# A change to a kernel

A Trainium2 kernel in raw Bass for eight cores. Each change is traced through the code before it is run; then its result is given, and at the end why.

## The inputs

From the reference program:

~~~python
kernel_name = 'mk_recurrent_d1_jaxref_1024_2ee045'
def setup_inputs(seed: int = 0):
    np.random.seed(seed)
    _w = jnp.asarray
    def _L0_attn_setup():
        import jax, jax.numpy as jnp
        import numpy as np
        import math
        H = 16
        N_EMBD = 1024
        EPS = 1e-05
        key = jax.random.key(seed)
        ks = jax.random.split(key, 6)
        B, T, C = (2, 2048, 1024)
        x = jax.random.normal(ks[0], (B, T, C), dtype=jnp.float32)
        s = 0.02
        Wq = jax.random.normal(ks[1], (C, N_EMBD), dtype=jnp.float32) * s
        Wk = jax.random.normal(ks[2], (C, N_EMBD), dtype=jnp.float32) * s
        Wv = jax.random.normal(ks[3], (C, N_EMBD), dtype=jnp.float32) * s
        Wo = jax.random.normal(ks[4], (N_EMBD, C), dtype=jnp.float32) * s
        return {'x': x, 'Wq': Wq, 'bq': jnp.zeros((N_EMBD,), jnp.float32), 'Wk': Wk, 'bk': jnp.zeros((N_EMBD,), jnp.float32), 'Wv': Wv, 'bv': jnp.zeros((N_EMBD,), jnp.float32), 'Wo': Wo, 'bo': jnp.zeros((C,), jnp.float32), 'gamma': jnp.ones((C,), jnp.float32), 'beta': jnp.zeros((C,), jnp.float32)}
    _L0_attn_in = _L0_attn_setup()
    def _L0_ffn_setup():
        import jax, jax.numpy as jnp
        import numpy as np
        DIM = 1024
        HIDDEN = 3072
        SCALE = 1.0 / 127.0
        def _dequant(w_int, dtype):
            return w_int.astype(dtype) * jnp.asarray(SCALE, dtype)
        key = jax.random.key(seed)
        k_x, k_g, k_u, k_d = jax.random.split(key, 4)
        x = jax.random.normal(k_x, (4, 2048, DIM), dtype=jnp.float32)
        w_gate = jax.random.randint(k_g, (HIDDEN, DIM), -127, 128, dtype=jnp.int32)
        w_up = jax.random.randint(k_u, (HIDDEN, DIM), -127, 128, dtype=jnp.int32)
        w_down = jax.random.randint(k_d, (DIM, HIDDEN), -127, 128, dtype=jnp.int32)
        return {'x': x, 'w_gate': w_gate, 'w_up': w_up, 'w_down': w_down}
    _L0_ffn_in = _L0_ffn_setup()
    _d = {
        "L0_attn_x": _L0_attn_in["x"],
        "L0_attn_Wq": _L0_attn_in["Wq"],
        "L0_attn_bq": _L0_attn_in["bq"],
        "L0_attn_Wk": _L0_attn_in["Wk"],
        "L0_attn_bk": _L0_attn_in["bk"],
        "L0_attn_Wv": _L0_attn_in["Wv"],
        "L0_attn_bv": _L0_attn_in["bv"],
        "L0_attn_Wo": _L0_attn_in["Wo"],
        "L0_attn_bo": _L0_attn_in["bo"],
        "L0_attn_gamma": _L0_attn_in["gamma"],
        "L0_attn_beta": _L0_attn_in["beta"],
        "L0_ffn_w_gate": _L0_ffn_in["w_gate"],
        "L0_ffn_w_up": _L0_ffn_in["w_up"],
        "L0_ffn_w_down": _L0_ffn_in["w_down"],
    }
    _x0 = _d["L0_attn_x"]
    _d["L0_attn_x"] = jax.random.normal(jax.random.fold_in(jax.random.key(seed), 1), (16, 2048, 1024), dtype=_x0.dtype)
    del _x0
    return _d
~~~

## The kernel

This version passes the check below. Parts that the changes do not touch are left out, as marked.

~~~python
import numpy as np
import ml_dtypes
from contextlib import ExitStack
import concourse.bass as bass
import concourse.mybir as mybir
from concourse.bass_utils import run_bass_kernel_spmd
F32 = mybir.dt.float32
BF16 = mybir.dt.bfloat16
I32 = mybir.dt.int32
AF = mybir.ActivationFunctionType
AL = mybir.AluOpType
AX = mybir.AxisListType
NB = 2
T = 2048
D = 1024
HID = 3072
NHC = 24
NHG = 8
def A(t, off, dims):
    return bass.AP(t, off, [list(d) for d in dims])
def build_program():
    nc = bass.Bass("TRN2", target_bir_lowering=False)
    x_in = nc.dram_tensor("x", [NB, T, D], F32, kind="ExternalInput")
# ... lines 24 to 31 stand in the diff
    heads_in = nc.dram_tensor("heads", [128, 128], BF16, kind="ExternalInput")
    pick_in = nc.dram_tensor("pick", [128, 2], F32, kind="ExternalInput")
    idf_in = nc.dram_tensor("identf", [128, 128], F32, kind="ExternalInput")
    y_out = nc.dram_tensor("y", [NB, T, D], F32, kind="ExternalOutput")
    scr_gu = nc.dram_tensor("scr_gu", [NHC, 128, 2048], BF16)
    scr_wd = nc.dram_tensor("scr_wd", [NHC // 2, 128, 2048], BF16)
    scr_wo = nc.dram_tensor("scr_wo", [2, 128, 8, D], BF16)
    scr_o = nc.dram_tensor("scr_o", [2, NB, D, T], BF16)
    ctx = ExitStack()
    def SB(n, s, d):
        return ctx.enter_context(nc.sbuf_tensor(n, s, d))
    def PS(n, s, d):
        return ctx.enter_context(nc.psum_tensor(n, s, d))
    def sem(n):
        return ctx.enter_context(nc.semaphore(n))
    MEM = SB("mem", [128, 204 * 256], F32)
    tri_s = SB("tri_s", [128, 128], F32)
    idf_s = SB("idf_s", [128, 128], F32)
    one_f = SB("one_f", [128, 128], F32)
# ... lines 51 to 57 stand in the diff
        o = int(kb * 256)
        return MEM[:, o:o + n]
    def b16(kb, n):
        o = int(kb * 256)
        return MEM[:, o:o + n // 2].bitcast(BF16)
    XN = b16(0, 16 * T)
    xn4 = XN.rearrange("p (h dc t) -> p h dc t", h=2, dc=8)
    def xn(part, dc, lo, n):
        o = (part * 8 + dc) * T + lo
        return XN[:, o:o + n]
    xt = [f32(128 + 4 * i, 1024) for i in range(3)]
    xnt = [f32(140 + 4 * i, 1024) for i in range(2)]
    st6 = [tiny[:, 0:12], tiny[:, 12:24]]
    mv = [tiny[:, 24:26], tiny[:, 26:28]]
    lnv = [tiny[:, 28:29], tiny[:, 29:30]]
    rs = [tiny[:, 30:31], tiny[:, 31:32]]
# ... lines 74 to 93 stand in the diff
    PK = tiny[:, 54:56]
    NEGM = [tiny[:, 56:58], tiny[:, 58:60]]
    AVB, SUMB, PJ = pb[4], pb[5], [pb[6], pb[7]]
# ... lines 97 to 102 left out
    vecs = [gamb, betb, bob]
# ... lines 104 to 114 left out
    wgu = [b16(184, 2048), b16(188, 2048), b16(152, 2048), b16(156, 2048)]
    wdt = [b16(192, 2048), b16(196, 2048)]
    ld_const = sem("ld_const")
    v_const = sem("v_const")
    ld_x = [sem("ld_x%d" % i) for i in range(3)]
    v_bn = sem("v_bn")
    v_mv = sem("v_mv")
    a_ln = sem("a_ln")
    a_rs = sem("a_rs")
    v_xn = sem("v_xn")
# ... lines 125 to 138 stand in the diff
    t_n = sem("t_n")
    v_rd = sem("v_rd")
    v_x = sem("v_x")
    t_x = sem("t_x")
# ... lines 143 to 149 stand in the diff
    t_av = sem("t_av")
    a_fl = sem("a_fl")
# ... lines 152 to 158 stand in the diff
    ld_ot = [sem("ld_ot0"), sem("ld_ot1")]
    t_op = sem("t_op")
    v_oe = sem("v_oe")
# ... lines 162 to 181 left out
    STEPS = [(qb, a) for qb in range(4) for a in range(0, 4 * qb + 4, 2)]
    ND = len(STEPS)
    PER_B = ND * NHG
    def tiles(d):
        qb, a = STEPS[d]
        out = []
        for st in (a, a + 1):
            lo = max(qb * 512, st * 128)
            for hh in range(2):
                out.append((st, hh, lo, qb * 512 + 512 - lo))
        return out
    def diag(d):
        qb, a = STEPS[d]
        return a >= 4 * qb
    def fill(pair, b, first):
# ... lines 197 to 202 left out
        if vload:
            seq += [(0, ("W", "v", vset, 0)), (0, ("W", "v", vset, 1))]
# ... lines 205 to 207 left out
        elif k < 6:
            groups += [("v", vset, 4 * (k % 2) + i) for i in range(4)]
        n = 0
        for gi, g in enumerate(groups):
            total = 48 if g[0] == "v" else 24
            cost = 0.5 if g[0] == "v" else 1.0
            for m in range(total):
                seq.append((cost, ("F", g, m, m + 1, m + 1 == total)))
                if m == total // 2 and 1 <= gi <= 8:
                    seq.append((0, ("N", pair, gi - 1)))
                if m == total // 2 and gi == 9:
                    seq.append((0, ("X", pair)))
            if gi == 3 and pair + 1 < NHG:
                seq.append((0, ("W", "k", pair + 1, 0)))
            if gi == 7:
                if pair + 1 < NHG:
                    seq.append((0, ("W", "q", pair + 1, 0)))
        if len(groups) == 8:
            seq += [(1e-3, ("N", pair, 7)), (1e-3, ("X", pair))]
        return seq
    def joined(events):
        out = []
        for e in events:
            if e[0] == "F" and out and out[-1][0] == "F" and out[-1][1] == e[1] and out[-1][3] == e[2]:
                out[-1] = ("F", e[1], out[-1][2], e[3], e[4])
            else:
                out.append(e)
        return out
    def attention_order(b):
# ... lines 237 to 242 stand in the diff
        def flush():
# ... lines 244 to 254 stand in the diff
                seq = [(0, ("W", "o", k, 0))] + seq
            mm = [s for s in seq if s[0] != 1e-3]
            tail = [s[1] for s in seq if s[0] == 1e-3]
# ... lines 258 to 269 stand in the diff
                    spent += mm[at][0]
                    part.append(mm[at][1])
                    at += 1
                for e in joined(part):
# ... lines 274 to 287 stand in the diff
    NW = [len(w) for w in WITEMS]
    def w_source(e):
        if e[1] == "o":
            return A(wo_in, e[2] * D, [[8 * D, 128], [1, D]])
        if e[1] == "v":
            return A(wv_in, (e[2] * 2 + e[3]) * 131072, [[1024, 128], [1, 1024]])
        return A(wqk_in, ({"q": 0, "k": 1}[e[1]] * NHG + e[2]) * 131072, [[1024, 128], [1, 1024]])
    kq_done, v_done = [], []
    g = 0
    for b in range(NB):
        at = {}
        for e in ORDER[b]:
            if e[0] == "F" and e[4]:
                g += 1
                at[e[1]] = g
        kq_done.append([at[("q", k, 3)] for k in range(NHG)])
        v_done.append([at[("v", k // 2, 7)] for k in range(NHG)])
    LASTD = [max(d for d in range(ND) if STEPS[d][0] == qb) for qb in range(4)]
    DIAGS = sum(diag(d) for d in range(ND))
    def mk_done(J):
        return 4 * (J // ND * DIAGS + sum(diag(d) for d in range(J % ND)))
    with nc.Block() as block:
        @block.sync
        def _(e):
            for dst, src in ((tri_s, tri_in), (heads_s, heads_in), (pick_s, pick_in),
                             (idf_s, idf_in), (bqk_s, bqk_in)):
                e.dma_start(out=dst[:, :], in_=src[:, :]).then_inc(ld_const, 16)
            iw = 0
            for b in range(NB):
                if b:
                    e.wait_ge(v_o2, b * 16)
# ... lines 319 to 325 stand in the diff
                    if tt >= 3:
# ... lines 327 to 357 stand in the diff
                    if ev[0] == "E2":
                        k, qb = ev[1], ev[2]
# ... lines 360 to 366 stand in the diff
                e.wait_ge(st_o[0], (b + 1) * 16 * 32)
                e.wait_ge(st_o[1], (b + 1) * 16 * 32)
                e.wait_ge(t_av, (b + 1) * PER_B)
                e.wait_ge(st_wo, 8 * 32)
                for i in range(3):
                    e.dma_start(out=vecs[i], in_=A(vec_in, i * D, [[0, 128], [1, D]])).then_inc(ld_vec, 16)
                for p in range(2):
                    e.dma_start(out=wosl[p], in_=A(scr_wo, p * D * D,
                                                   [[8 * D, 128], [1, 8 * D]])).then_inc(ld_wo, 16)
                for tt in range(16):
# ... lines 377 to 379 left out
                    for p in range(2):
                        e.dma_start(out=ofm[p][s].rearrange("p (dc j) -> p dc j", dc=8),
                                    in_=A(scr_o, (p * NB + b) * D * T + tt * 128,
                                          [[T, 128], [128 * T, 8], [1, 128]])).then_inc(ld_ot[s], 16)
                e.wait_ge(v_s, (b + 1) * 16)
                if b == 0:
                    e.wait_ge(cast_w, 16 * 9)
                for tb in range(8):
                    for hc in range(NHC):
# ... lines 389 to 392 left out
                        e.dma_start(out=wgu[s], in_=A(scr_gu, hc * 128 * 2048,
                                                      [[2048, 128], [1, 2048]])).then_inc(ld_gu[s], 16)
                    for h2 in range(NHC // 2):
# ... lines 396 to 399 left out
                        elif n >= 2:
                            e.wait_ge(t_dl, (b * 8 + tb) * 4)
                        e.dma_start(out=wdt[s], in_=A(scr_wd, h2 * 128 * 2048,
                                                      [[2048, 128], [1, 2048]])).then_inc(ld_wd[s], 16)
                    for s in range(2):
                        tt = tb * 2 + s
                        n = b * 16 + tt
                        if n >= 2:
                            e.wait_ge(v_o2, n - 1)
                        e.dma_start(out=xt2[s], in_=A(x_in, (b * T + tt * 128) * D,
# ... lines 410 to 466 stand in the diff
            e.wait_ge(v_const, 4)
            r = 0
            nn = 0
            J = 0
            q = 0
            iw = 0
            need_rd = [0, 0]
            need_neg = [0, 0]
            w_at = {"k": 0, "q": 0, "v": 0, "o": 0}
            for b in range(NB):
                for tt in range(16):
                    n = b * 16 + tt
                    e.wait_ge(v_xn, n + 1)
                    for g in range(2):
# ... lines 481 to 485 left out
                        for j in range(4):
                            dc = g * 4 + j
                            ins = e.transpose(pb[m % 6][:, j * 128:(j + 1) * 128],
# ... lines 489 to 491 left out
                for ev in ORDER[b]:
                    if ev[0] == "W":
                        iw += 1
                        w_at[ev[1]] = iw
                    elif ev[0] == "F":
# ... lines 497 to 505 stand in the diff
                            half, mm = divmod(m, 24)
                            wp, xp = ((0, 0), (0, 1), (1, 0))[mm // 8]
                            dc = mm % 8
                            if kind == "v":
                                ins = e.matmul(bank[:, half * 256:half * 256 + 256],
                                               xn(xp, dc, (2 * i + half) * 128, 128),
                                               WS["v"][wp][:, dc * 256:dc * 256 + 256],
                                               start=(mm == 0), stop=(mm == 23))
                            else:
                                ins = e.matmul(bank[:, 0:512], WS[kind][wp][:, dc * 128:dc * 128 + 128],
                                               xn(xp, dc, i * 512, 512), start=(mm == 0), stop=(mm == 23))
                        if last:
                            ins.then_inc(t_pj, 1)
                            r += 1
# ... lines 520 to 525 stand in the diff
                        need_rd[x] = nn
# ... lines 527 to 533 stand in the diff
                        need_neg[x] = nx
                    elif ev[0] == "S":
                        _, k, d = ev
                        (K0, K1), (Q0, Q1) = KQ[k % 2]
                        if d == 0:
                            e.wait_ge(v_pl, kq_done[b][k])
                        for t0 in (0, 2):
                            if J:
                                e.wait_ge(a_ex, 4 * (J - 1) + t0 + 2)
                            for i, (kx, qx) in enumerate(((K0, Q0), (K0, Q1), (K1, Q0))):
                                for t in (t0, t0 + 1):
                                    st, hh, lo, N = tiles(d)[t]
                                    rr = slice(hh * 64, hh * 64 + 64)
                                    ins = e.matmul(pb[t][:, 0:N], kx[rr, st * 128:st * 128 + 128],
                                                   qx[rr, lo:lo + N], start=(i == 0), stop=(i == 2),
                                                   tile_position=(hh * 64, 0))
                                    if i == 2:
                                        ins.then_inc(t_sc, 1)
                        J += 1
                    elif ev[0] == "AV":
                        _, k, d = ev
                        ja = b * PER_B + k * ND + d
                        qb, a = STEPS[d]
                        Vh, Vl = V[(k // 2) % 2]
                        last = d + 1 == ND or STEPS[d + 1][0] != qb
                        if a == 0:
# ... lines 560 to 562 left out
                            e.wait_ge(v_pl, v_done[b][k])
                        for t0 in (0, 2):
                            e.wait_ge(v_pp, 4 * ja + t0 + 2)
                            for i in range(5):
                                for t in (t0, t0 + 1):
                                    st, hh, lo, N = tiles(d)[t]
# ... lines 569 to 578 left out
                        ins.then_inc(t_av, 1)
# ... lines 580 to 599 left out
                for tb in range(8):
                    t0 = tb * 256
                    for hc in range(NHC):
# ... lines 603 to 605 left out
                        for gu in range(2):
# ... lines 607 to 613 left out
                            for xp in range(2):
                                for dc in range(8):
                                    ins = e.matmul(pb[2 * gu + s][:, 0:256],
                                                   wgu[n % 4][:, (gu * 8 + dc) * 128:(gu * 8 + dc + 1) * 128],
                                                   xn(xp, dc, t0, 256), start=(xp == 0 and dc == 0),
# ... lines 619 to 623 left out
                    for hc in range(NHC):
# ... lines 625 to 628 left out
                        for t2 in range(2):
                            for oh in range(2):
                                for p in range(2):
                                    ins = e.matmul(pb[t2 * 2 + oh][:, 0:512],
# ... lines 633 to 641 left out
        def _(e):
            e.wait_ge(v_const, 4)
            J = 0
# ... lines 645 to 650 stand in the diff
                        n = b * 16 + i
                        e.wait_ge(v_mv, n + 1)
                        if n >= 2:
                            e.wait_ge(v_xn, n - 1)
                        e.activation(lnv[n % 2], mv[n % 2][:, 1:2], AF.Ln, bias=EPS).then_inc(a_ln, 1)
                        e.wait_ge(a_ln, n + 1)
                        e.activation(rs[n % 2], lnv[n % 2], AF.Exp, scale=-0.5).then_inc(a_rs, 1)
                    if i >= 2:
                        tt = i - 2
                        for g in range(2):
                            m = tt * 2 + g
                            e.wait_ge(t_tr, b * 32 + m + 1)
                            e.activation(xn4[:, 0, g * 4:g * 4 + 4, tt * 128:(tt + 1) * 128],
# ... lines 664 to 702 stand in the diff
                        e.wait_ge(t_av, b * PER_B + ev[1] * ND + LASTD[ev[2]] + 1)
                        if q:
                            e.wait_ge(a_li, q)
# ... lines 706 to 709 left out
                        e.activation(LI[q % 2], LN, AF.Exp, scale=-1.0).then_inc(a_li, 1)
                        q += 1
                    elif ev[0] == "E2":
                        n = b * 32 + ev[1] * 4 + ev[2]
# ... lines 714 to 720 stand in the diff
                    if b or tt:
                        e.wait_ge(a_sqc, b * 16 + tt)
                    e.activation(sqc, s_tile(tt), AF.Square,
# ... lines 724 to 727 left out
                e.activation(rc16, rc16, AF.Exp, scale=-0.5).then_inc(a_rsc, 1)
                e.wait_ge(v_s, (b + 1) * 16)
                e.wait_ge(t_op, (b + 1) * 32)
                for tb in range(8):
                    for hc in range(NHC):
# ... lines 733 to 737 left out
                        e.activation(sil[s], pb[s][:, 0:256], AF.Silu, scale=1.0 / 127.0).then_inc(a_sil, 1)
# ... lines 739 to 741 left out
                        e.activation(hact[0][:, hc * 256:(hc + 1) * 256], hfl[s], AF.Copy).then_inc(a_hh, 1)
                    for t2 in range(2):
                        tt = tb * 2 + t2
                        n = b * 16 + tt
                        for h in range(2):
# ... lines 747 to 749 left out
                            e.activation(gt[:, h * 512:(h + 1) * 512], pb[t2 * 2 + h][:, 0:512], AF.Silu,
                                         scale=1.0 / 127.0).then_inc(a_g, 1)
                        e.wait_ge(v_o2, n + 1)
                        e.dma_start(out=A(y_out, (b * T + tt * 128) * D, [[D, 128], [1, D]]),
# ... lines 754 to 757 left out
        def _(e):
# ... lines 759 to 761 left out
            e.memset(NEGM[0], 0.0).then_inc(v_const, 1)
            e.wait_ge(ld_const, 80)
            J = 0
# ... lines 765 to 770 stand in the diff
                    if i < 16:
                        n = b * 16 + i
                        e.wait_ge(ld_x[n % 3], 16 * (n // 3 + 1))
                        for g in range(2):
                            if n >= 2:
                                e.wait_ge(v_mv, n - 1)
                            e.bn_stats(st6[n % 2][:, 6 * g:6 * g + 6],
                                       xt[n % 3][:, g * 512:(g + 1) * 512]).then_inc(v_bn, 1)
# ... lines 779 to 782 left out
                    if 1 <= i <= 16:
# ... lines 784 to 787 left out
                        e.tensor_scalar(xnt[n % 2], xt[n % 3], mv[n % 2][:, 0:1], rs[n % 2],
                                        AL.subtract, AL.mult).then_inc(v_xn, 1)
                    if i >= 2:
                        tt = i - 2
                        for g in range(2):
                            m = tt * 2 + g
                            e.wait_ge(a_hi, b * 32 + m + 1)
# ... lines 795 to 826 stand in the diff
                        x = (r - 1) % 2
                        e.wait_ge(t_n, nn + 1)
                        nx = b * NHG + pair
                        if i == 0 and nx:
                            e.wait_ge(v_x, 4 * nx)
                        e.reduce_max(KM[0][:, i:i + 1], PJ[x][:, 0:512], axis=AX.X).then_inc(v_rd, 1)
                        nn += 1
                        if i == 7:
                            e.wait_ge(v_rd, nn)
                            if nx:
                                e.wait_ge(t_x, nx)
                            e.reduce_max(MX, KM[0].rearrange("p (w c) -> p w c", w=2), axis=AX.X).then_inc(v_x, 1)
# ... lines 839 to 845 stand in the diff
                        nx = b * NHG + ev[1]
                        x = (r - 1) % 2
                        e.wait_ge(t_x, nx + 1)
                        if nx >= 2:
                            e.wait_ge(a_ex, 4 * ND * (nx - 1))
# ... lines 851 to 879 stand in the diff
                    e.wait_ge(t_op, b * 32 + n + 1)
                    e.tensor_add(s_tile(tt)[:, oh * 512:(oh + 1) * 512], pb[n % 4][:, 0:512],
                                 bob[:, oh * 512:(oh + 1) * 512]).then_inc(v_oe, 1)
                e.wait_ge(v_oe, 32 * (b + 1))
                for tt in range(16):
                    e.reduce_sum(suc[:, tt:tt + 1], s_tile(tt), axis=AX.X).then_inc(v_sumc, 1)
# ... lines 886 to 891 left out
                e.scalar_tensor_tensor(m2c, ssqc, 1.0 / 1024.0, m2c, AL.mult, AL.subtract).then_inc(v_stc, 1)
# ... lines 893 to 895 left out
                for tt in range(16):
                    a = s_tile(tt)
                    e.tensor_scalar(a, a, negmuc[:, tt:tt + 1], rc16[:, tt:tt + 1],
                                    AL.add, AL.mult).then_inc(v_n2, 1)
# ... lines 900 to 904 left out
                for tb in range(8):
                    for hc in range(NHC):
# ... lines 907 to 913 left out
                        e.scalar_tensor_tensor(hfl[s], pb[2 + s][:, 0:256], 1.0 / 127.0, sil[s],
                                               AL.mult, AL.mult).then_inc(v_h, 1)
# ... lines 916 to 936 left out
def kernel(L0_attn_x, L0_attn_Wq, L0_attn_bq, L0_attn_Wk, L0_attn_bk,
           L0_attn_Wv, L0_attn_bv, L0_attn_Wo, L0_attn_bo,
           L0_attn_gamma, L0_attn_beta,
           L0_ffn_w_gate, L0_ffn_w_up, L0_ffn_w_down):
    f32 = np.float32
    x = np.ascontiguousarray(np.asarray(L0_attn_x, dtype=f32))
    tri = np.triu(np.ones((128, 128), dtype=f32))
    heads = np.zeros((128, 128), dtype=f32)
    heads[0:64, 0:64] = 1.0
    heads[64:128, 64:128] = 1.0
    pick = np.zeros((128, 2), dtype=f32)
    pick[0, 0] = 1.0
    pick[64, 1] = 1.0
    def by_pair(w):
        return np.asarray(w, dtype=f32).reshape(8, 128, NHG, 128).transpose(2, 1, 0, 3)
    wqk = np.ascontiguousarray(np.stack([by_pair(w) for w in (L0_attn_Wq, L0_attn_Wk)]))
# ... lines 953 to 962 stand in the diff
    wgu = np.ascontiguousarray(np.stack([by_chunk(L0_ffn_w_gate), by_chunk(L0_ffn_w_up)], axis=2)
# ... lines 964 to 970 stand in the diff
        m = dict(base)
        m["x"] = np.ascontiguousarray(x[2 * c:2 * c + 2])
        in_maps.append(m)
    nc = _get_nc()
    res = run_bass_kernel_spmd(nc, in_maps, core_ids=list(range(8)))
    out = np.concatenate([r["y"].reshape(2, T, D) for r in res.results], axis=0)
    return out.astype(np.float32)
~~~

## The check

Each version is built for the chip and then run in the instruction-level simulator with its race detector on. The run must end, and the outputs must be finite and agree with the reference within bounds. A version can fail by a data race, a semaphore race, a deadlock, NaN or inf, wrong values, a read of memory that it has not written, or a refusal by the build. The simulator fills memory that was never written with NaN and refuses most reads of bytes that still belong to an earlier tile.

## Change 1, to the kernel above

~~~diff
--- before.py
+++ after.py
@@ -24,8 +24,8 @@
     wqk_in = nc.dram_tensor("wqk", [2, NHG, 128, 8, 128], F32, kind="ExternalInput")
     wv_in = nc.dram_tensor("wv", [NHG // 2, 2, 128, 4, 256], F32, kind="ExternalInput")
     wo_in = nc.dram_tensor("wo", [128, 8, D], F32, kind="ExternalInput")
-    bqk_in = nc.dram_tensor("bqk", [128, 16], F32, kind="ExternalInput")
-    vec_in = nc.dram_tensor("vecs", [4, D], F32, kind="ExternalInput")
+    bqk_in = nc.dram_tensor("bqkv", [128, 24], F32, kind="ExternalInput")
+    vec_in = nc.dram_tensor("vecs", [3, D], F32, kind="ExternalInput")
     wgu_in = nc.dram_tensor("wgu", [NHC, 128, 2 * 8 * 128], I32, kind="ExternalInput")
     wd_in = nc.dram_tensor("wd", [NHC // 2, 128, 2 * D], I32, kind="ExternalInput")
     tri_in = nc.dram_tensor("tri", [128, 128], F32, kind="ExternalInput")
@@ -51,7 +51,7 @@
     heads_s = SB("heads_s", [128, 128], BF16)
     one_b = SB("one_b", [128, 64], BF16)
     pick_s = SB("pick_s", [128, 2], F32)
-    bqk_s = SB("bqk_s", [128, 16], F32)
+    bqk_s = SB("bqk_s", [128, 24], F32)
     tiny = SB("tiny", [128, 64], F32)
     pb = [PS("pb%d" % i, [128, 512], F32) for i in range(8)]
     def f32(kb, n):
@@ -74,20 +74,18 @@
     EPS = tiny[:, 32:33]
     KQ = [[[b16(64 + 16 * s + 8 * w + 4 * p, T) for p in range(2)] for w in range(2)] for s in range(2)]
     V = [[b16(96 + 16 * s + 8 * p, 4096) for p in range(2)] for s in range(2)]
-    PT = [f32(128 + 2 * i, 512) for i in range(4)]
+    PT = [[f32(128 + 2 * i, 512) for i in range(4)], [f32(kb, 512) for kb in (176, 178, 196, 198)]]
     PH = [[b16(136 + 4 * s + i, 512) for i in range(4)] for s in range(2)]
     PL = [[b16(144 + 4 * s + i, 512) for i in range(4)] for s in range(2)]
     WS = {"k": [b16(152, 1024), b16(154, 1024)], "q": [b16(156, 1024), b16(158, 1024)],
           "v": [b16(160, 2048), b16(164, 2048)], "o": [b16(200, 1024), b16(202, 1024)]}
     WST = [f32(168, 1024), f32(172, 1024)]
-    EV = [f32(176, 512), f32(178, 512)]
     SQ = [b16(180, 512), b16(181, 512)]
     LN = f32(182, 512)
     LI = [f32(184, 512), f32(186, 512)]
     O32 = [f32(188, 512), f32(190, 512)]
     OH = [b16(192, 512), b16(193, 512)]
     OL = [b16(194, 512), b16(195, 512)]
-    BV = f32(196, 1024)
     KM = [tiny[:, 34:42], tiny[:, 42:50]]
     MX = tiny[:, 50:52]
     COL = tiny[:, 52:53]
@@ -125,14 +123,12 @@
     t_tr = sem("t_tr")
     a_hi = sem("a_hi")
     v_lo = sem("v_lo")
-    ld_bv = sem("ld_bv")
     cast_w = sem("cast_w")
     ld_w = [sem("ld_w0"), sem("ld_w1")]
-    p_wh = sem("p_wh")
-    p_w = sem("p_w")
+    a_wh = sem("a_wh")
+    v_w = sem("v_w")
     st_wo = sem("st_wo")
     t_pj = sem("t_pj")
-    v_pe = sem("v_pe")
     a_sq = sem("a_sq")
     a_ev = sem("a_ev")
     v_pl = sem("v_pl")
@@ -143,7 +139,7 @@
     v_neg = sem("v_neg")
     t_sc = sem("t_sc")
     a_ex = sem("a_ex")
-    p_mk = sem("p_mk")
+    v_mk = sem("v_mk")
     a_ph = sem("a_ph")
     v_ph = sem("v_ph")
     v_pp = sem("v_pp")
@@ -152,7 +148,7 @@
     a_li = sem("a_li")
     v_ml = sem("v_ml")
     a_oh = sem("a_oh")
-    p_ol = sem("p_ol")
+    v_ol = sem("v_ol")
     st_o = [sem("st_o0"), sem("st_o1")]
     ld_vec = sem("ld_vec")
     ld_wo = sem("ld_wo")
@@ -237,6 +233,8 @@
         ev = []
         late = []
         def put(e):
+            if e[0] == "F" and e[4]:
+                flush()
             ev.append(e)
             if e[0] == "F" and e[4]:
                 late.append(("G", e[1]))
@@ -244,11 +242,12 @@
             ev.extend(late)
             late.clear()
         for e in joined([e for _, e in fill(0, b, True)]):
-            if e[0] == "F" and e[4] and len(late):
+            if e[0] == "N":
                 flush()
             put(e)
         flush()
         ev.append(("S", 0, 0))
+        ends = []
         for k in range(NHG):
             seq = fill(k + 1, b, False) if k + 1 < NHG else []
             if b == 0:
@@ -258,12 +257,13 @@
             total = sum(c for c, _ in mm)
             at = 0
             spent = 0.0
-            last = ND - 4
+            last = ND - 5 if tail else ND - 4
             for d in range(ND):
                 j = k * ND + d + 1
                 if j < PER_B:
                     ev.append(("S", j // ND, j % ND))
-                    flush()
+                ev.extend(ends)
+                ends.clear()
                 part = []
                 goal = total * (d + 1) / (last + 1)
                 while at < len(mm) and (spent < goal - 1e-9 or d >= last):
@@ -274,14 +274,14 @@
                     if e[0] == "N":
                         flush()
                     put(e)
-                if tail and d >= ND - 3:
-                    flush()
+                flush()
+                if tail and d in (ND - 4, ND - 2):
                     ev.append(tail.pop(0))
                 ev.append(("AV", k, d))
                 if d + 1 == ND or STEPS[d + 1][0] != STEPS[d][0]:
                     ev.append(("E", k, STEPS[d][0]))
-                    late.append(("E2", k, STEPS[d][0]))
-        flush()
+                    ends.append(("E2", k, STEPS[d][0]))
+        ev.extend(ends)
         return ev
     ORDER = [attention_order(b) for b in range(NB)]
     WITEMS = [[e for e in ORDER[b] if e[0] == "W"] for b in range(NB)]
@@ -319,7 +319,6 @@
                     e.wait_ge(t_dl, b * 32)
                     e.wait_ge(st_y[0], 128 * b)
                     e.wait_ge(st_y[1], 128 * b)
-                e.dma_start(out=BV, in_=A(vec_in, 3 * D, [[0, 128], [1, D]])).then_inc(ld_bv, 16)
                 nload = 0
                 for tt in range(16):
                     n = b * 16 + tt
@@ -327,31 +326,22 @@
                         e.wait_ge(v_xn, n - 2)
                     e.dma_start(out=xt[n % 3], in_=A(x_in, (b * T + tt * 128) * D,
                                                      [[D, 128], [1, D]])).then_inc(ld_x[n % 3], 16)
-                    if tt >= 2 and nload < 6:
-                        if iw >= 2:
-                            e.wait_ge(p_w, iw - 1)
+                    if tt in (2, 3):
                         e.dma_start(out=WST[iw % 2], in_=w_source(WITEMS[b][nload])).then_inc(ld_w[iw % 2], 16)
                         iw += 1
                         nload += 1
-                        if nload == 4:
-                            break
-                for tt in range(tt + 1, 16):
-                    n = b * 16 + tt
-                    e.wait_ge(v_xn, n - 2)
-                    e.dma_start(out=xt[n % 3], in_=A(x_in, (b * T + tt * 128) * D,
-                                                     [[D, 128], [1, D]])).then_inc(ld_x[n % 3], 16)
                 q = b * 32
                 wo_n = 0
                 for ev in ORDER[b]:
                     if ev[0] == "W":
                         ahead = 2 + WITEMS[b].index(ev)
                     if ev[0] == "W" and nload < NW[b] and nload <= ahead:
-                        e.wait_ge(p_w, iw - 1)
+                        e.wait_ge(v_w, iw - 1)
                         e.dma_start(out=WST[iw % 2], in_=w_source(WITEMS[b][nload])).then_inc(ld_w[iw % 2], 16)
                         iw += 1
                         nload += 1
                     if ev[0] == "W" and ev[1] == "o":
-                        e.wait_ge(p_w, sum(NW[:b]) + WITEMS[b].index(ev) + 1)
+                        e.wait_ge(v_w, sum(NW[:b]) + WITEMS[b].index(ev) + 1)
                         for p in range(2):
                             e.dma_start(out=A(scr_wo, p * D * D + ev[2] * D, [[8 * D, 128], [1, D]]),
                                         in_=WS["o"][p]).then_inc(st_wo, 16)
@@ -360,7 +350,7 @@
                         e.wait_ge(a_oh, q + 1)
                         e.dma_start(out=A(scr_o, (b * D + k * 128) * T + qb * 512, [[T, 128], [1, 512]]),
                                     in_=OH[q % 2]).then_inc(st_o[q % 2], 16)
-                        e.wait_ge(p_ol, q + 1)
+                        e.wait_ge(v_ol, q + 1)
                         e.dma_start(out=A(scr_o, ((NB + b) * D + k * 128) * T + qb * 512, [[T, 128], [1, 512]]),
                                     in_=OL[q % 2]).then_inc(st_o[q % 2], 16)
                         q += 1
@@ -410,57 +400,20 @@
                                                       [[D, 128], [1, D]])).then_inc(ld_x2[s], 16)
         @block.gpsimd
         def _(e):
-            iw = 0
-            q = 0
-            J = 0
-            mk = 0
-            wo_n = 0
             ncast = 0
-            pj = 0
-            e.wait_ge(ld_const, 80)
-            for b in range(NB):
-                for ev in ORDER[b]:
-                    if ev[0] == "W":
-                        hi, lo = WS[ev[1]]
-                        if ev[1] == "v":
-                            hi, lo = [t[:, ev[3] * 1024:ev[3] * 1024 + 1024] for t in (hi, lo)]
-                        e.wait_ge(ld_w[iw % 2], 16 * (iw // 2 + 1))
-                        if ev[1] == "o":
-                            e.wait_ge(st_wo, 32 * wo_n)
-                            wo_n += 1
-                        else:
-                            e.wait_ge(t_pj, pj)
-                        e.tensor_copy(hi, WST[iw % 2]).then_inc(p_wh, 1)
-                        e.wait_ge(p_wh, iw + 1)
-                        e.tensor_sub(lo, WST[iw % 2], hi).then_inc(p_w, 1)
-                        iw += 1
-                    elif ev[0] == "F" and ev[4]:
-                        pj += 1
-                    elif ev[0] == "S":
-                        d = ev[2]
-                        if diag(d):
-                            for t in range(4):
-                                e.wait_ge(a_ex, 4 * J + t + 1)
-                                e.tensor_tensor(PT[t][:, 0:128], PT[t][:, 0:128], tri_s[:, :],
-                                                AL.mult).then_inc(p_mk, 1)
-                        if b == 0 and d == 4 and ncast < 9:
-                            for _ in range(2 if ncast < 8 else 1):
-                                i = ncast
-                                if i < 6:
-                                    e.dma_start(out=A(scr_gu, i * 4 * 262144, [[2048, 512], [1, 2048]]),
-                                                in_=A(wgu_in, i * 4 * 262144, [[2048, 512], [1, 2048]])).then_inc(cast_w, 16)
-                                else:
-                                    i -= 6
-                                    e.dma_start(out=A(scr_wd, i * 4 * 262144, [[2048, 512], [1, 2048]]),
-                                                in_=A(wd_in, i * 4 * 262144, [[2048, 512], [1, 2048]])).then_inc(cast_w, 16)
-                                ncast += 1
-                        J += 1
-                    elif ev[0] == "E2":
-                        e.wait_ge(a_oh, q + 1)
-                        if q >= 2:
-                            e.wait_ge(st_o[q % 2], 32 * (q // 2))
-                        e.tensor_sub(OL[q % 2], O32[q % 2], OH[q % 2]).then_inc(p_ol, 1)
-                        q += 1
+            for ev in ORDER[0]:
+                if ev[0] == "S" and ev[2] == 4:
+                    e.wait_ge(a_ex, 4 * (ev[1] * ND + ev[2]) + 4)
+                    for _ in range(2 if ncast < 8 else 1):
+                        i = ncast
+                        if i < 6:
+                            e.dma_start(out=A(scr_gu, i * 4 * 262144, [[2048, 512], [1, 2048]]),
+                                        in_=A(wgu_in, i * 4 * 262144, [[2048, 512], [1, 2048]])).then_inc(cast_w, 16)
+                        elif i < 9:
+                            i -= 6
+                            e.dma_start(out=A(scr_wd, i * 4 * 262144, [[2048, 512], [1, 2048]]),
+                                        in_=A(wd_in, i * 4 * 262144, [[2048, 512], [1, 2048]])).then_inc(cast_w, 16)
+                        ncast += 1
         @block.tensor
         def _(e):
             e.wait_ge(ld_const, 80)
@@ -497,9 +450,10 @@
                         _, (kind, idx, i), m0, m1, last = ev
                         bank = PJ[r % 2]
                         if m0 == 0:
-                            e.wait_ge(p_w, w_at[kind])
+                            e.wait_ge(v_w, w_at[kind])
                             if r >= 2:
-                                e.wait_ge(v_pe, r - 1)
+                                e.wait_ge(a_ev, r - 1)
+                                e.wait_ge(v_pl, r - 1)
                             e.wait_ge(v_rd, need_rd[r % 2])
                             e.wait_ge(v_neg, need_neg[r % 2])
                         for m in range(m0, m1):
@@ -520,6 +474,8 @@
                     elif ev[0] == "N":
                         x = (r - 1) % 2
                         e.wait_ge(a_sq, nn + 1)
+                        e.wait_ge(a_ev, r)
+                        e.wait_ge(v_pl, r)
                         e.matmul(PJ[x][:, 0:512], heads_s[:, :], SQ[nn % 2],
                                  start=True, stop=True).then_inc(t_n, 1)
                         nn += 1
@@ -527,7 +483,8 @@
                     elif ev[0] == "X":
                         x = (r - 1) % 2
                         e.wait_ge(v_rd, nn)
-                        e.wait_ge(v_pe, r)
+                        e.wait_ge(a_ev, r)
+                        e.wait_ge(v_pl, r)
                         nx = b * NHG + ev[1] + 1
                         e.wait_ge(v_x, 4 * nx)
                         e.matmul(PJ[x][:, 0:2], one_f[:, :], PK, start=True, stop=True).then_inc(t_x, 1)
@@ -645,6 +602,9 @@
             q = 0
             r = 0
             nn = 0
+            iw = 0
+            wo_n = 0
+            e.wait_ge(ld_const, 80)
             for b in range(NB):
                 for i in range(18):
                     if i < 16:
@@ -664,39 +624,55 @@
                                          pb[m % 6][:, 0:512].rearrange("p (dc j) -> p dc j", dc=4),
                                          AF.Copy).then_inc(a_hi, 1)
                 for ev in ORDER[b]:
-                    if ev[0] == "F" and ev[4]:
+                    if ev[0] == "W":
+                        hi = WS[ev[1]][0]
+                        if ev[1] == "v":
+                            hi = hi[:, ev[3] * 1024:ev[3] * 1024 + 1024]
+                        e.wait_ge(ld_w[iw % 2], 16 * (iw // 2 + 1))
+                        if ev[1] == "o":
+                            e.wait_ge(st_wo, 32 * wo_n)
+                            wo_n += 1
+                        else:
+                            e.wait_ge(t_pj, r)
+                        e.activation(hi, WST[iw % 2], AF.Copy).then_inc(a_wh, 1)
+                        iw += 1
+                    elif ev[0] == "F" and ev[4]:
                         kind, idx, i = ev[1]
-                        e.wait_ge(v_pe, r + 1)
+                        e.wait_ge(t_pj, r + 1)
                         if kind == "v":
-                            dst = V[idx % 2][0][:, i * 512:(i + 1) * 512]
+                            e.activation(V[idx % 2][0][:, i * 512:(i + 1) * 512], PJ[r % 2][:, 0:512],
+                                         AF.Copy).then_inc(a_ev, 1)
                         else:
-                            dst = KQ[idx % 2]["kq".index(kind)][0][:, i * 512:(i + 1) * 512]
+                            c = (8 if kind == "k" else 0) + idx
+                            e.activation(KQ[idx % 2]["kq".index(kind)][0][:, i * 512:(i + 1) * 512],
+                                         PJ[r % 2][:, 0:512], AF.Identity,
+                                         bias=bqk_s[:, c:c + 1]).then_inc(a_ev, 1)
                             if nn >= 2:
                                 e.wait_ge(t_n, nn - 1)
-                            e.activation(SQ[nn % 2], EV[r % 2], AF.Square).then_inc(a_sq, 1)
+                            e.activation(SQ[nn % 2], PJ[r % 2][:, 0:512], AF.Square,
+                                         bias=bqk_s[:, c:c + 1]).then_inc(a_sq, 1)
                             nn += 1
-                        e.activation(dst, EV[r % 2], AF.Copy).then_inc(a_ev, 1)
                         r += 1
                     elif ev[0] == "S":
                         _, k, d = ev
                         if d == 0:
                             e.wait_ge(v_neg, b * NHG + k + 1)
+                        if J >= 2:
+                            e.wait_ge(t_av, J - 1)
+                            e.wait_ge(v_pp, 4 * (J - 1))
                         for t in range(4):
                             st, hh, lo, N = tiles(d)[t]
                             e.wait_ge(t_sc, 4 * J + t + 1)
-                            if J:
-                                e.wait_ge(v_pp, 4 * (J - 1) + t + 1)
-                            e.activation(PT[t][:, 0:N], pb[t][:, 0:N], AF.Exp,
-                                         bias=NEGM[k % 2][:, hh:hh + 1]).then_inc(a_ex, 1)
-                            if t % 2:
-                                N0 = tiles(d)[t - 1][3]
+                            e.activation(PT[J % 2][t][:, 0:N], pb[t][:, 0:N], AF.Exp,
+                                         bias=NEGM[k % 2][:, hh:hh + 1], scale=0.125).then_inc(a_ex, 1)
+                            if t >= 2:
+                                t1 = 2 * (t - 2)
+                                N1 = tiles(d)[t1][3]
                                 if diag(d):
-                                    e.wait_ge(p_mk, mk_done(J) + t)
+                                    e.wait_ge(v_mk, mk_done(J) + t1 + 1)
                                 else:
-                                    e.wait_ge(a_ex, 4 * J + t)
-                                if J >= 2:
-                                    e.wait_ge(t_av, J - 1)
-                                e.activation(PH[J % 2][t - 1][:, 0:N0], PT[t - 1][:, 0:N0],
+                                    e.wait_ge(a_ex, 4 * J + t1 + 1)
+                                e.activation(PH[J % 2][t1][:, 0:N1], PT[J % 2][t1][:, 0:N1],
                                              AF.Copy).then_inc(a_ph, 1)
                         J += 1
                     elif ev[0] == "E":
@@ -714,7 +690,8 @@
                         e.wait_ge(v_ml, n + 1)
                         if n >= 2:
                             e.wait_ge(st_o[n % 2], 32 * (n // 2))
-                        e.activation(OH[n % 2], O32[n % 2], AF.Copy).then_inc(a_oh, 1)
+                        e.activation(OH[n % 2], O32[n % 2], AF.Identity,
+                                     bias=bqk_s[:, 16 + ev[1]:17 + ev[1]]).then_inc(a_oh, 1)
                 e.wait_ge(ld_vec, 48 * (b + 1))
                 for tt in range(16):
                     e.wait_ge(v_oe, b * 32 + 2 * tt + 2)
@@ -765,6 +742,8 @@
             q = 0
             r = 0
             rl = 0
+            iw = 0
+            qo = 0
             nn = 0
             for b in range(NB):
                 for i in range(18):
@@ -795,32 +774,27 @@
                             e.tensor_sub(xn4[:, 1, g * 4:g * 4 + 4, tt * 128:(tt + 1) * 128],
                                          pb[m % 6][:, 0:512].rearrange("p (dc j) -> p dc j", dc=4),
                                          xn4[:, 0, g * 4:g * 4 + 4, tt * 128:(tt + 1) * 128]).then_inc(v_lo, 1)
-                e.wait_ge(ld_bv, 16 * (b + 1))
                 for ev in ORDER[b]:
-                    if ev[0] == "F" and ev[4]:
-                        kind, idx, i = ev[1]
-                        e.wait_ge(t_pj, r + 1)
-                        if r >= 2:
-                            e.wait_ge(a_ev, r - 1)
-                            e.wait_ge(v_pl, r - 1)
-                        if kind == "v":
-                            bv = BV[:, idx * 256:idx * 256 + 256].unsqueeze(1).broadcast_to([128, 2, 256])
-                            e.tensor_tensor(EV[r % 2].rearrange("p (h j) -> p h j", h=2),
-                                            PJ[r % 2][:, 0:512].rearrange("p (h j) -> p h j", h=2),
-                                            bv, AL.add).then_inc(v_pe, 1)
-                        else:
-                            c = (8 if kind == "k" else 0) + idx
-                            e.tensor_scalar(EV[r % 2], PJ[r % 2][:, 0:512], bqk_s[:, c:c + 1],
-                                            0.5 if kind == "k" else 0.25, AL.add, AL.mult).then_inc(v_pe, 1)
+                    if ev[0] == "W":
+                        hi, lo = WS[ev[1]]
+                        if ev[1] == "v":
+                            hi, lo = [t[:, ev[3] * 1024:ev[3] * 1024 + 1024] for t in (hi, lo)]
+                        e.wait_ge(a_wh, iw + 1)
+                        e.tensor_sub(lo, WST[iw % 2], hi).then_inc(v_w, 1)
+                        iw += 1
+                    elif ev[0] == "F" and ev[4]:
                         r += 1
                     elif ev[0] == "G":
                         kind, idx, i = ev[1]
+                        e.wait_ge(a_ev, rl + 1)
                         if kind == "v":
                             hi, lo = [V[idx % 2][p][:, i * 512:(i + 1) * 512] for p in range(2)]
+                            e.tensor_sub(lo, PJ[rl % 2][:, 0:512], hi).then_inc(v_pl, 1)
                         else:
+                            c = (8 if kind == "k" else 0) + idx
                             hi, lo = [KQ[idx % 2]["kq".index(kind)][p][:, i * 512:(i + 1) * 512] for p in range(2)]
-                        e.wait_ge(a_ev, rl + 1)
-                        e.tensor_sub(lo, EV[rl % 2], hi).then_inc(v_pl, 1)
+                            e.scalar_tensor_tensor(lo, PJ[rl % 2][:, 0:512], bqk_s[:, c:c + 1], hi,
+                                                   AL.add, AL.subtract).then_inc(v_pl, 1)
                         rl += 1
                     elif ev[0] == "N":
                         _, pair, i = ev
@@ -839,7 +813,7 @@
                             e.wait_ge(v_x, 4 * nx + 1)
                             e.tensor_add(COL, MX[:, 0:1], MX[:, 1:2]).then_inc(v_x, 1)
                             e.wait_ge(v_x, 4 * nx + 2)
-                            e.tensor_scalar(COL, COL, -0.505, -0.01, AL.mult, AL.add).then_inc(v_x, 1)
+                            e.tensor_scalar(COL, COL, -0.505 / 8.0, -0.01, AL.mult, AL.add).then_inc(v_x, 1)
                             e.wait_ge(v_x, 4 * nx + 3)
                             e.tensor_scalar(PK, pick_s[:, :], COL, None, AL.mult).then_inc(v_x, 1)
                     elif ev[0] == "X":
@@ -851,29 +825,40 @@
                         e.tensor_copy(NEGM[ev[1] % 2], PJ[x][:, 0:2]).then_inc(v_neg, 1)
                     elif ev[0] == "S":
                         d = ev[2]
-                        for t in range(4):
-                            if t % 2 == 0:
-                                t1 = t + 1
-                                N1 = tiles(d)[t1][3]
-                                if diag(d):
-                                    e.wait_ge(p_mk, mk_done(J) + t1 + 1)
-                                e.wait_ge(a_ex, 4 * J + t1 + 1)
-                                if J >= 2:
-                                    e.wait_ge(t_av, J - 1)
-                                e.tensor_copy(PH[J % 2][t1][:, 0:N1], PT[t1][:, 0:N1]).then_inc(v_ph, 1)
-                                e.wait_ge(a_ph, 2 * J + t // 2 + 1)
-                            else:
-                                e.wait_ge(v_ph, 2 * J + t // 2 + 1)
+                        for t0 in (0, 2):
+                            if diag(d):
+                                for t in (t0, t0 + 1):
+                                    e.wait_ge(a_ex, 4 * J + t + 1)
+                                    e.tensor_tensor(PT[J % 2][t][:, 0:128], PT[J % 2][t][:, 0:128], tri_s[:, :],
+                                                    AL.mult).then_inc(v_mk, 1)
+                                e.wait_ge(v_mk, mk_done(J) + t0 + 2)
+                            t = t0 + 1
                             N = tiles(d)[t][3]
-                            e.tensor_sub(PL[J % 2][t][:, 0:N], PT[t][:, 0:N],
+                            e.wait_ge(a_ex, 4 * J + t + 1)
+                            if J >= 2 and t0 == 0:
+                                e.wait_ge(t_av, J - 1)
+                            e.tensor_copy(PH[J % 2][t][:, 0:N], PT[J % 2][t][:, 0:N]).then_inc(v_ph, 1)
+                            e.wait_ge(v_ph, 2 * J + t0 // 2 + 1)
+                            e.tensor_sub(PL[J % 2][t][:, 0:N], PT[J % 2][t][:, 0:N],
+                                         PH[J % 2][t][:, 0:N]).then_inc(v_pp, 1)
+                            t = t0
+                            e.wait_ge(a_ph, 2 * J + t0 // 2 + 1)
+                            e.tensor_sub(PL[J % 2][t][:, 0:N], PT[J % 2][t][:, 0:N],
                                          PH[J % 2][t][:, 0:N]).then_inc(v_pp, 1)
                         J += 1
                     elif ev[0] == "E":
                         e.wait_ge(a_li, q + 1)
                         if q >= 2:
-                            e.wait_ge(p_ol, q - 1)
+                            e.wait_ge(v_ol, q - 1)
                         e.tensor_mul(O32[q % 2], AVB[:, 0:512], LI[q % 2]).then_inc(v_ml, 1)
                         q += 1
+                    elif ev[0] == "E2":
+                        e.wait_ge(a_oh, qo + 1)
+                        if qo >= 2:
+                            e.wait_ge(st_o[qo % 2], 32 * (qo // 2))
+                        e.scalar_tensor_tensor(OL[qo % 2], O32[qo % 2], bqk_s[:, 16 + ev[1]:17 + ev[1]], OH[qo % 2],
+                                               AL.add, AL.subtract).then_inc(v_ol, 1)
+                        qo += 1
                 e.wait_ge(ld_vec, 48 * (b + 1))
                 for n in range(32):
                     tt, oh = n // 2, n % 2
@@ -953,10 +938,10 @@
     wv = np.asarray(L0_attn_Wv, dtype=f32).reshape(2, 4, 128, NHG // 2, 256).transpose(3, 0, 2, 1, 4)
     wv = np.ascontiguousarray(wv)
     wo = np.ascontiguousarray(np.asarray(L0_attn_Wo, dtype=f32).reshape(8, 128, D).transpose(1, 0, 2))
-    bqk = np.ascontiguousarray(np.concatenate(
-        [np.asarray(v, dtype=f32).reshape(8, 128).T for v in (L0_attn_bq, L0_attn_bk)], axis=1))
+    bqkv = np.ascontiguousarray(np.concatenate(
+        [np.asarray(v, dtype=f32).reshape(8, 128).T for v in (L0_attn_bq, L0_attn_bk, L0_attn_bv)], axis=1))
     vecs = np.ascontiguousarray(np.stack(
-        [np.asarray(v, dtype=f32) for v in (L0_attn_gamma, L0_attn_beta, L0_attn_bo, L0_attn_bv)]))
+        [np.asarray(v, dtype=f32) for v in (L0_attn_gamma, L0_attn_beta, L0_attn_bo)]))
     def by_chunk(w):
         w = np.asarray(w, dtype=np.int32).reshape(NHC, 128, 8, 128)
         return w.transpose(0, 3, 2, 1)
@@ -964,7 +949,7 @@
                                ).reshape(NHC, 128, 2048)
     wd = np.asarray(L0_ffn_w_down, dtype=np.int32).T.reshape(NHC // 2, 2, 128, D)
     wd = np.ascontiguousarray(wd.transpose(0, 2, 1, 3)).reshape(NHC // 2, 128, 2 * D)
-    base = dict(wqk=wqk, wv=wv, wo=wo, bqk=bqk, vecs=vecs, wgu=wgu, wd=wd, tri=tri,
+    base = dict(wqk=wqk, wv=wv, wo=wo, bqkv=bqkv, vecs=vecs, wgu=wgu, wd=wd, tri=tri,
                 heads=heads.astype(ml_dtypes.bfloat16), pick=pick, identf=np.eye(128, dtype=f32))
     in_maps = []
     for c in range(8):
~~~

### Trace

1. Hunks in order.
- `bqk_in` becomes "bqkv" [128, 24]; `vec_in` becomes [3, D]; `bqk_s` becomes [128, 24].
- `PT` becomes two sets of four: kb 128..134 and (176, 178, 196, 198). `EV` and `BV` go.
- Semaphores: `ld_bv`, `p_wh`, `p_w`, `v_pe`, `p_mk`, `p_ol` go; `a_wh`, `v_w`, `v_mk`, `v_ol` come.
- `attention_order`: `put` flushes before a finishing F; N flushes; E2 goes into `ends`; `last` is ND-5 with a tail, and tails come at d = ND-4 and ND-2.
- sync: the BV load goes, two weight loads at tt 2 and 3, waits renamed.
- gpsimd: only the nine cast DMAs remain.
- tensor: an F waits for `a_ev` and `v_pl`; N and X wait for both at r.
- scalar: W high halves, F from PSUM with bias, exp with scale 0.125, PH for t1 = 0 and 2, OH with bias.
- vector: W low halves, G from PSUM, masks, PH odd, PL, E2.
- host: bqkv, three vecs.

2. Memory. Old EV held kb 176 to 180 and BV held 196 to 200. New PT set 1 takes 176, 178, 196, 198 at 512 fp32 = 2 KiB each, so 176–180 and 196–200. SQ starts at 180, WS["o"] at 200, OL ends at 196. PT set 0 is 128–136 and PH starts at 136. No overlap among the attention buffers, and no growth except 32 bytes for `bqk_s`. `wdt[1]` at 196 and `wgu` at 184 belong to the later phase; the load of batch 0 `wdt[1]` overlaps PT set 1, and follows `e.wait_ge(t_av, (b + 1) * PER_B)` on sync. The last AV needs `v_pp` = 4·PER_B, which follows all PT reads by vector; scalar's reads come before `a_ph`, which vector waits on before its `v_pp`. Closed.

3. Does batch 1 write PT over late first-batch data? xt is at 128–140, so batch 1's x loads overwrite PT set 0 after `v_o2` 16. PT set 1 in batch 1 is written after phase work that used `wdt` at 196; scalar's first batch 1 exp waits on `v_neg`, hence on F events, hence on transposes and x loads, which follow `e.wait_ge(t_dl, b * 32)`. Closed. In batch 0, xt at 128–140 and xnt at 140–148 share bytes with PT set 0, PH and PL: S(0,0) follows all F of the prologue, whose xn needs all transposes.

4. Weight staging at the front. WST is 168–176. Loads at tt 2 and 3 use iw%2 slots; in batch 0, iw = 0 and 1, no predecessor. In batch 1, iw starts at NW[0]; the earlier readers of WST finished before `t_av` PER_B, because every W precedes its F groups; o items end with `v_w` waited by sync itself before the `scr_wo` store. The old code waited `p_w` iw-1. For batch 1, `v_o2` 16 orders everything earlier. Closed.

Then, in the event loop, nload starts at 2. At the first W, ahead = 2 + 0; nload 2 <= 2, `v_w` >= iw-1 = 1 and load item 2 into slot 0. Item 0 has then been split. At W index j, load item j+2 after `v_w` >= j+1: slot reuse is exact. Both readers of WST are then done: scalar's copy precedes `v_w` through `a_wh`. Does each item get loaded? One per W, to NW. `WITEMS[b].index(ev)` needs unique tuples: W "k" pair, "q" pair, "v" vset half and "o" k are distinct.

5. Deadlock through W on sync: an "o" item waits for `v_w` of itself, already loaded two ahead. Sync blocks at E2 on `a_oh` and `v_ol`, in event order. If sync waits at E2, the engines reach E2 after events preceding it in ORDER, all W of which are loaded. Closed.

6. W on scalar. `e.wait_ge(t_pj, r)` where r counts F ends before W in ORDER; scalar already waited `t_pj` r in its own F. The buffer WS[kind] high was read by F matmuls before that. But a W of kind "k" for the next pair sits in the middle of groups: after gi == 3, whose groups finished by then in ORDER; `joined` does not cross a W. Kind k is replaced after gi 3, with groups 0–3 being k as the F counts imply (kinds come on omitted lines; the passing version had the same `t_pj` rule on Pool with the same count). The low half: vector's `tensor_sub(lo)` waits `a_wh` iw+1, which follows that `t_pj`. Tensor waits `v_w` w_at. `v_w` implies the high half through `a_wh`. Closed.

For "o", `st_wo` 32·wo_n covers both stores of each previous o; low half follows through `a_wh`. In batch 1 there are no o items (`if b == 0`), so `wo_n` stays.

7. F end: tensor writes PJ[r%2], waits `a_ev` r-1 and `v_pl` r-1: groups 0..r-2 evacuated. SQ also reads PJ on scalar, from the same group. For kq the sequence is `a_ev`, then SQ reading the bank, then `a_sq`. Before group r+2 writes bank r%2, is the SQ read of group r ordered? An N for that group waits `a_sq` on tensor before its matmul, so if N of group r comes before F m0 of group r+2 in tensor order, closed. In `fill`, N(gi-1) is placed mid-group gi, hence before group gi+1 starts. Group index r is gi-1, next group gi, then gi+1 = r+2. Closed. For the last group with 8 groups, the tail N comes before the next pair's first group.

8. N writes heads product into PJ[(r-1)%2], the bank of the just finished group; tensor now waits `a_sq`, `a_ev` r, `v_pl` r. Vector must do G of that group before it waits `t_n` at N. `put` for N: the main loop flushes before N, so G precedes N. In the prologue, `if e[0] == "N": flush()`. For tail N: `flush()` runs before `tail.pop(0)`. For X, in the seq case at gi 9: the X comes after N of gi 8. X waits `v_pl` r with r-1 the just-ended group gi 8: has its G been emitted? X is put mid-group gi 9, and group 8's end was followed by `late`; `flush()` after each d or at N. In the loop, X with no flush before it while G of group 8 sits in late is possible if the end of group 8 and X fall in one `part`.

9. Test that case: gi == 9 needs N at gi 8 handled (1 <= gi <= 8 gives N pair gi-1 for groups 0..7). Groups 8 and up are v kinds. If group 8's end and group 9's half lie in one part, ORDER has F8end, F9 first half, X, later G8. Tensor at X waits `v_pl` r, needing vector's G8; vector meets X before G8 and waits `t_x`: a cycle. So the part size matters. A part covers total/(last+1). ND = 2+4+6+8 = 20; a v group costs 24 and so does a kq group. With v groups, groups number 12 and total = 288; tail is empty as len is 12, last = 16, goal per d = 288/17 = 16.94.

10. Positions: group 8 ends at spent 216; X comes after 25 matmuls of group 9 at 0.5, i.e. 228.5. Part boundaries are at the first item reaching 16.94·n: n = 12 gives 203.3, n = 13 gives 220.2, n = 14 gives 237.2. Boundary 220.2 lies between 216 and 228.5, so `flush()` after d = 12 emits G8 before X. Zero-cost o/W entries do not move this. The prologue: fill(0, b, True) for first=True includes v groups maybe; there X arrives with no flush of its own. Prologue order: `put` of F8 end first flushes, then late=[G8]; F9's first half is put; then X. The lines of group construction for `first` are omitted, yet if the prologue reaches gi 9 then X comes with G8 still in late.11. That prologue case must be resolved. `v_done` needs ("v", 0..3, 7), and each set has i = 0..7, so 32 v groups. `groups += [("v", vset, 4 * (k % 2) + i) for i in range(4)]` under `k < 6` gives at most 6·4 = 24. The other 8 must come from the preceding, omitted branch, which `first` can only select for the prologue. Group order is fixed by printed lines: N pair gi-1 at gi 1..8 waits for `a_sq`, which scalar raises only for k and q, so groups 0–7 are k and q, and 8–15 are v. `len(groups) == 8` is false, so X comes only at gi == 9, m = 24.

12. The prologue by hand, batch 0. Mid group 8: N(0,7) flushes, G7 is emitted. F8 ends: `put` calls `flush()` (late empty), appends F8, then `late = [G8]`. Next from `joined`: F9 with m 0..25, e[4] false, so no flush. Next X: `if e[0] == "N"` is false, `put` appends it. Then F9 m 25..48 with e[4] true: flush emits G8. ORDER therefore reads F8, F9a, X, G8, F9b. W entries add no flush.

13. Semaphores there. Tensor has ended groups 0..8, r = 9. At X it executes `e.wait_ge(a_ev, r)`, which scalar meets, then `e.wait_ge(v_pl, r)` = 9. Vector has executed G0..G7, so `v_pl` = 8. Vector goes on in ORDER: F8 adds r only; F9a nothing; X: `e.wait_ge(t_x, nx + 1)` = 1. `t_x` is raised only by tensor's X matmul. Vector's G8 stands after its X. Tensor waits on vector, vector on tensor. Before the change the same tensor line was `e.wait_ge(v_pe, r)`, raised at vector's F event ahead of X, which explains why that order worked. Could other increments raise `v_pl`? Only the two G forms do. The cycle is closed.

14. The remaining places, briefly. F-end flush: F with r >= 2 waits `v_pl` r-1, meeting G of group r-2, which `put`'s flush emits before the F end of r-1. Attention steps: PT[J%2] is rewritten after `t_av` J-1 and `v_pp` 4(J-1), so step J-2 has been read. Scalar at t = 2 and 3 handles t1 = 0 and 2; diagonal masks need `a_ex` t0+1, while scalar awaits `v_mk` mk_done+1, then mk_done+3; vector's second pair needs `a_ph` 2J+1 first, given at t = 2. At t = 3 scalar has issued exp 3 before waiting for mask 3. No cycle. The vector PSUM forms take one PSUM tensor input each, legal.

15. Values. Dropping 0.5·0.25 = 1/8 is returned by `scale=0.125` and `-0.505 / 8.0`. bv moves to the normalised output, valid because softmax weights sum to one; column 16 + pair is per feature row. No fault there.

16. Forecast: the build may complete, but in the first batch's prologue tensor and vector wait on each other at X, on every schedule, before any attention step runs. Scalar then waits for `t_pj`, sync for later events. The one omitted support is the group list of the prologue, which the counts in step 11 pin down. A hang is expected first.

Verdict before the run: it deadlocks (chance of passing: 6 in 100).

### Result

The version failed with a data race.

~~~text
PsumBankConflict: PSUM bank conflict (core 0): DVE READ(pb6) and the earlier Activation READ(pb6) both use PSUM bank 6, partitions 0-31, and nothing orders them: the earlier instruction is Activation instruction #70 and engine DVE is only synchronized with Activation instructions through #69.
Prior Instruction I-40706 : ACT Activation out=[dt.bfloat16@mem_set+92160:[[104448, 128], [1, 512]]] in=[dt.float32@pb6_set:[[512, 128], [1, 512]], dt.float32@bqk_s_set+8:[[24, 128], [1, 1]], 1, 0] func=ActivationFunctionType.Square  update:S[a_sq]++1
Current Instruction I-49250 : DVE TensorScalarPtr out=[dt.bfloat16@mem_set+34816:[[104448, 128], [1, 512]]] in=[dt.float32@pb6_set:[[512, 128], [1, 512]], dt.float32@bqk_s_set+8:[[24, 128], [1, 1]], dt.bfloat16@mem_set+32768:[[104448, 128], [1, 512]]] op0=AluOpType.add reverse0=False op1=AluOpType.subtract reverse1=False apply_transpose=False is_tensor_scalar_addr=False is_scalar_tensor_tensor=True is_tensor_tensor_scan=False negate_second_output=False  update:S[v_pl]++1
~~~

## Trying a fix

DVE's G `scalar_tensor_tensor` and ACT's `Square` both read pb6, which is PJ[0]. The change moved both reads from the SBUF buffer `EV` to PSUM. Scalar issues Identity, raising `a_ev`, then `Square`; vector waits only for `a_ev` rl+1. This covers Activation #69, the Identity, but not #70, the `Square`. Two engines may not read one bank and quadrant unordered. Vector's wait must cover both Activation reads. Issuing `Square` first does so without another counter, and also makes tensor's `a_ev` waits cover it. Steps 12 and 13 find a second fault: X before G8 in the prologue. `flush()` must precede X; the attention loop gets the same guard, so it no longer rests on part boundaries.

~~~diff
--- before.py
+++ after.py
@@ -243,5 +243,5 @@
             late.clear()
         for e in joined([e for _, e in fill(0, b, True)]):
-            if e[0] == "N":
+            if e[0] in ("N", "X"):
                 flush()
             put(e)
@@ -272,5 +272,5 @@
                     at += 1
                 for e in joined(part):
-                    if e[0] == "N":
+                    if e[0] in ("N", "X"):
                         flush()
                     put(e)
@@ -645,11 +645,11 @@
                         else:
                             c = (8 if kind == "k" else 0) + idx
-                            e.activation(KQ[idx % 2]["kq".index(kind)][0][:, i * 512:(i + 1) * 512],
-                                         PJ[r % 2][:, 0:512], AF.Identity,
-                                         bias=bqk_s[:, c:c + 1]).then_inc(a_ev, 1)
                             if nn >= 2:
                                 e.wait_ge(t_n, nn - 1)
                             e.activation(SQ[nn % 2], PJ[r % 2][:, 0:512], AF.Square,
                                          bias=bqk_s[:, c:c + 1]).then_inc(a_sq, 1)
+                            e.activation(KQ[idx % 2]["kq".index(kind)][0][:, i * 512:(i + 1) * 512],
+                                         PJ[r % 2][:, 0:512], AF.Identity,
+                                         bias=bqk_s[:, c:c + 1]).then_inc(a_ev, 1)
                             nn += 1
                         r += 1
~~~

`a_ev` now follows both ACT reads, so G starts after them. Its added dependence on `t_n` nn-1 is safe: that N stands earlier in ORDER and needs only earlier groups. With G8 before X, tensor gets `v_pl` 9 before vector waits for `t_x`. Counts, buffers and arithmetic stay the same. The main risk is a later conflict that the first one hid, perhaps where the left-out output-phase waits meet the new buffers. Chance of passing: 80 in 100.

The patched version passed the check.

The run confirms that the reordered activations and the two guards together pass; it was not run on a chip. The patch cures the read overlap: `a_ev` now comes from ACT's last read of the bank. It gives up the Identity's freedom to run ahead of the `t_n` wait and the `Square`. Neither `flush()` guard was tested alone. By step 10 the one in the attention loop is a precaution, since G8 is already flushed there.

## Why change 1 failed

The deciding rule is on the Trainium skill's PSUM page: two engines may not use one bank and quadrant at once, read against read included. In the earlier kernel vector alone evacuated the bank, into `EV`, and scalar read that SBUF copy after `v_pe`.

A run on the chip can go wrong too: that page records ScalarE-read with VectorE-read raising `PSUM_COLLISION`, with wrong data mostly returned, when the reads overlap in time.

The trace in hindsight. Step 7 went wrong. It saw "SQ reading the bank" after `a_ev`, but tested that read only against tensor's later write, never against G, which reads the same `PJ` bank. Listing both engines' accesses per bank, with the increment each wait covers, would have shown the gap. Step 14's look at the vector PSUM forms asked only about legality.

The cycle at X in steps 12 and 13 follows from the printed order, given step 11's group list, which is inferred because lines that build it are left out, but no run shows it: the conflict comes at the first k group, and the patched version flushes G8 before X. Step 16 was therefore wrong to expect the hang first.

To carry over. When a change lets a second engine access PSUM directly, list every access by two different engines to each bank and quadrant, reads included, and check that each such pair is ordered. Where one engine must follow several compute accesses of the other and awaits that engine's increment, an increment on the last of them or on a later compute instruction of that engine covers them all; one on an earlier instruction does not cover the rest.
